# A change to a kernel

A Trainium2 kernel in raw Bass. Each change is traced through the code before it is run; then its result is given, and at the end why.

## The inputs

From the reference program:

~~~python
kernel_name = 'mk_hybrid_d1_jaxref_r8_0f6c97'
~~~

The reference program's inputs, by name, type and shape:

~~~text
L0_attn_a_x: float32 [8, 512, 128]
L0_attn_a_Wq: float32 [128, 16, 64]
L0_attn_a_Wk: float32 [128, 16, 64]
L0_attn_a_Wv: float32 [128, 16, 64]
L0_attn_a_Wo: float32 [16, 64, 128]
L0_attn_a_proj: float32 [64, 64]
L0_attn_a_W1: float32 [128, 512]
L0_attn_a_b1: float32 [512]
L0_attn_a_W2: float32 [512, 128]
L0_attn_a_b2: float32 [128]
L0_attn_a_ln1_g: float32 [128]
L0_attn_a_ln1_b: float32 [128]
L0_attn_a_ln2_g: float32 [128]
L0_attn_a_ln2_b: float32 [128]
L0_attn_b_wq: float32 [128, 128]
L0_attn_b_bq: float32 [128]
L0_attn_b_wk: float32 [128, 128]
L0_attn_b_bk: float32 [128]
L0_attn_b_wv: float32 [128, 128]
L0_attn_b_bv: float32 [128]
L0_attn_b_wo: float32 [128, 128]
L0_attn_b_bo: float32 [128]
L0_ffn_ln1_g: float32 [128]
L0_ffn_ln1_b: float32 [128]
L0_ffn_ln2_g: float32 [128]
L0_ffn_ln2_b: float32 [128]
L0_ffn_Wq: float32 [128, 128]
L0_ffn_Wk: float32 [128, 128]
L0_ffn_Wv: float32 [128, 128]
L0_ffn_Wo: float32 [128, 128]
L0_ffn_Wg: float32 [128, 8]
L0_ffn_W1: float32 [8, 128, 512]
L0_ffn_b1: float32 [8, 512]
L0_ffn_W2: float32 [8, 512, 128]
L0_ffn_b2: float32 [8, 128]
~~~

## The kernel

This version passes the check below. Parts that the changes do not touch are left out, as marked.

~~~python
import math
from contextlib import ExitStack
import numpy as np
import concourse.bass as bass
from concourse import mybir
F32 = mybir.dt.float32
BF16 = mybir.dt.bfloat16
ALU = mybir.AluOpType
ACT = mybir.ActivationFunctionType
AX = mybir.AxisListType
RMAX = bass.bass_isa.ReduceOp.max
P = 128
BATCHES, SEQ = 8, 512
QT = SEQ // P
TILES = BATCHES * QT
HEADS = 16
PH, PD, PM = 16, 64, 64
CH = PH * PM // P
# ... lines 19 to 21 left out
HD = P // HEADS
GROUPS = 4
GH = HEADS // GROUPS
STEPS = BATCHES * GROUPS
PARTS = 3
ROWS = HD * PARTS * PARTS
STACK = ROWS + PARTS
# ... lines 29 to 36 left out
    def sb(self, name, shape, dt=F32):
        return self.ctx.enter_context(self.nc.sbuf_tensor(name, shape, dt))
    def sem(self, name):
        self.sems.append(self.nc.alloc_semaphore(name))
        return self.sems[-1]
# ... lines 42 to 47 left out
def tile_of(buf, t):
    return flat(buf[:, bass.ds(t, 1), :])
def tiles_of(buf, b, n=QT):
    return buf[:, bass.ds(b * n, n), :]
class Norm:
# ... lines 53 to 63 left out
    def vector(self, dve, k, src, dst):
        self.measure(dve, k, src)
        return self.apply(dve, k, src, dst)
    def measure(self, dve, k, src):
        nc = self.nc
        for i in range(QT):
            last = nc.vector.bn_stats(self.stats[:, i, :], src[i])
# ... lines 71 to 76 left out
    def apply(self, dve, k, src, dst):
        dve.wait_ge(self.rstd_done, k + 1)
        dve.wait_ge(self.var_done, k + 1)
        for i in range(QT):
            last = self.nc.vector.tensor_scalar(dst[i], src[i], self.mv[:, i, 0:1], self.rstd[:, i:i + 1],
                                                ALU.subtract, ALU.mult)
# ... lines 83 to 88 left out
def build(nc, d, out, layers=3, probe=None):
    ctx = ExitStack()
    with ctx:
        st = Store(nc, ctx)
        ps = ctx.enter_context(nc.psum_tensor("ps", [P, 8, 512], F32))
# ... lines 94 to 99 left out
        with ExitStack() as rest:
            sm = Store(nc, rest)
            v_all = sm.sb("v_all", [P, TILES, P])
            ctx_all = sm.sb("ctx_all", [P, TILES, P])
            for layer in range(3):
                rope = layer == 1
                name = f"L{layer}"
                w = load_attention_weights(nc, d, c, name, rope, sm, layer)
                with ExitStack() as attention:
                    a = attention_memory(nc, Store(nc, attention), name)
                    attention_front(nc, name, rope, c, w, a, ps, x_res, y_all, v_all)
                    attention_main(nc, name, rope, c, a, ps, v_all, ctx_all)
                if rope:
# ... lines 113 to 149 left out
def load_x(nc, st, d, x_res):
    x_loaded = st.sem("x_loaded")
    xv = d["L0_attn_a_x"].rearrange("b (n p) e -> p (b n) e", p=P)
    with nc.Block() as block:
        @block.sync
        def _(sp):
            for b in range(BATCHES):
                sp.dma_start(x_res[:, b * QT:(b + 1) * QT, :], xv[:, b * QT:(b + 1) * QT, :]).then_inc(x_loaded, 16)
            sp.wait_ge(x_loaded, 16 * BATCHES)
def performer(nc, d, c, ps, x_res, y_all):
    with ExitStack() as mem:
        st = Store(nc, mem)
# ... lines 162 to 165 left out
def performer_weights(nc, st, d, c, ps):
# ... lines 167 to 178 left out
    rows = {}
    for n in ("b2", "ln1_g", "ln1_b", "ln2_g", "ln2_b"):
        w[n] = rows[n] = st.sb("a_" + n, [P, P])
    with ExitStack() as temp:
# ... lines 183 to 188 left out
        loaded = st.sem("a_w_loaded")
# ... lines 190 to 193 left out
        n_loads = 13 + len(rows)
        with nc.Block() as block:
            @block.sync
            def _(sp):
                def load(dst, src):
                    sp.dma_start(dst, src).then_inc(loaded, 16)
                sp.wait_ge(zeroed, 1)
# ... lines 201 to 211 left out
                for n, dst in rows.items():
                    load(dst[:], d["L0_attn_a_" + n].partition_broadcast(P))
                sp.wait_ge(loaded, 16 * n_loads)
# ... lines 215 to 219 left out
            def _(pe):
                pe.wait_ge(loaded, 16 * n_loads)
                nc.tensor.transpose(ps[:, 0, 0:P], projp[:], c["ident"][:]).then_inc(turned, 1)
                for i, src in enumerate((wq, wk, wv)):
                    for j in range(CH):
                        last = nc.tensor.transpose(ps[:, 1 + 2 * i + j // 4, (j % 4) * P:(j % 4 + 1) * P],
                                                   src[:, j * P:(j + 1) * P], c["ident"][:])
# ... lines 227 to 254 left out
def performer_keys(nc, st, c, w, ps, x_res, y_all):
# ... lines 256 to 263 left out
    yt = t.sb("k_yt", [P, 2, SEQ])
# ... lines 265 to 291 left out
    with nc.Block() as block:
        @block.vector
        def _(dve):
# ... lines 295 to 300 left out
            def batch(b, par, more):
                for i in range(QT):
                    n = b * QT + i
                    if i == 3 and more:
                        normalise(b + 1, 1 - par)
                    dve.wait_ge(dd_ready, n + 1)
                    nc.vector.tensor_reduce(tmax[:, par, i:i + 1], ps[:, 2:4, :].rearrange("p a b -> p (a b)"),
                                            AX.X, ALU.max).then_inc(max_done, 1)
                    dve.wait_ge(sq_ready, n + 1)
                    nc.vector.tensor_reduce(ssq[:, i % 2, :], sq[:, i % 2, :].rearrange("p (h k) -> p h k", h=PH),
                                            AX.X, ALU.add).then_inc(ssq_ready, 1)
                    dve.wait_ge(ssq_ready, n + 1)
                    if i == 0:
                        at(dve, g_ready, b)
                    nc.vector.scalar_tensor_tensor(
                        e[:, par, i, :].rearrange("p (h m) -> p h m", h=PH),
                        ssq[:, i % 2, :].rearrange("p (h o) -> p h o", o=1).to_broadcast([P, PH, PM]), -1.0 / 16,
                        ps[:, 2:4, :].rearrange("p a (h m) -> p (a h) m", m=PM), ALU.mult, ALU.add).then_inc(e_ready, 1)
                dve.wait_ge(max_done, b * QT + QT)
                nc.vector.reduce_max(bmax[:, par:par + 1], tmax[:, par, :], AX.X).then_inc(bmax_ready, 1)
            normalise(0, 0)
            batch(0, 0, True)
            with nc.vector.Fori(0, (BATCHES - 2) // 2) as u:
                for j in range(2):
                    batch(u * 2 + (1 + j), 1 - j, True)
            batch(BATCHES - 1, 1, False)
        @block.gpsimd
        def _(pool):
            def save_y(b, par):
                pool.wait_ge(y_ready, b + 1)
                nc.gpsimd.tensor_copy(tiles_of(y_all, b), ya[:, par, :, 0:P]).then_inc(y_saved, 1)
            def batch(b, par, more):
                if more:
                    norm.pool(pool, b + 1)
                    save_y(b + 1, 1 - par)
                pool.wait_ge(bmax_ready, b + 1)
                nc.gpsimd.tensor_tensor(gate[:, par:par + 1], c["minus"][0:1, :], c["minus"][0:1, :], ALU.mult)
                nc.gpsimd.partition_all_reduce(bpeak[:, par:par + 1], bmax[:, par:par + 1], P, RMAX).then_inc(peak_ready, 1)
                at(pool, exp_done, b)
                pool.wait_ge(peak_ready, b + 1)
                nc.gpsimd.tensor_tensor(nl[:, par:par + 1], bpeak[:, par:par + 1], c["minus"][:], ALU.mult).then_inc(nl_ready, 1)
                nc.gpsimd.tensor_copy(peak[:, bass.ds(b, 1)], bpeak[:, par:par + 1]).then_inc(peak_saved, 1)
            norm.pool(pool, 0)
            save_y(0, 0)
            batch(0, 0, True)
            with nc.gpsimd.Fori(0, (BATCHES - 2) // 2) as u:
                for j in range(2):
                    batch(u * 2 + (1 + j), 1 - j, True)
            batch(BATCHES - 1, 1, False)
        @block.scalar
        def _(act):
            def save_sums(b):
                act.wait_ge(g_ready, b + 2)
                flat_sums = flat(sums[:, bass.ds(b, 1), :])
                for i in range(3):
                    n = min(3, CH - 3 * i) * A
                    nc.scalar.copy(flat_sums[:, 3 * i * A:3 * i * A + n], ps[:, 4 + i, 0:n])
                nc.scalar.copy(flat(ysum[:, bass.ds(b, 1), :]), ps[:, 7, 0:A]).then_inc(g_saved, 1)
            def batch(b, par, before):
                act.wait_ge(yt_ps, b + 1)
                nc.scalar.copy(yt[:, par, :], ps[:, 7, :]).then_inc(yt_ready, 1)
                for i in range(QT):
                    n = b * QT + i
                    act.wait_ge(k_ready, n + 1)
                    at(act, ssq_ready, n - 1)
                    nc.scalar.activation(sq[:, i % 2, :], ps[:, 0:2, :].rearrange("p a b -> p (a b)"),
                                         ACT.Square).then_inc(sq_ready, 1)
                    if i == 1 and before:
                        save_sums(b - 1)
                act.wait_ge(nl_ready, b + 1)
                act.wait_ge(e_ready, b * QT + QT)
                whole = e[:, par, :, :].rearrange("p i f -> p (i f)")
                nc.scalar.activation(whole, whole, ACT.Exp, bias=nl[:, par:par + 1]).then_inc(exp_done, 1)
            act.sem_inc(exp_done, 1)
            act.sem_inc(g_saved, 1)
            batch(0, 0, False)
            with nc.scalar.Fori(0, (BATCHES - 2) // 2) as u:
                for j in range(2):
                    batch(u * 2 + (1 + j), 1 - j, True)
            batch(BATCHES - 1, 1, True)
            save_sums(BATCHES - 1)
        @block.tensor
        def _(pe):
# ... lines 384 to 397 left out
            def batch(b, par, before):
                pe.wait_ge(y_ready, b + 1)
                at(pe, g_saved, b)
                for i in range(QT):
                    last = nc.tensor.transpose(ps[:, 7, i * P:(i + 1) * P], ya[:, par, i, 0:P], c["ident"][:])
                last.then_inc(yt_ps, 1)
                pe.wait_ge(yt_ready, b + 1)
                for i in range(QT):
                    n = b * QT + i
                    tile = yt[:, par, i * P:(i + 1) * P]
                    at(pe, sq_ready, n)
                    for half in range(2):
                        last = nc.tensor.matmul(ps[:, half, :], tile, w["wk"][:, half * 512:(half + 1) * 512],
                                                start=True, stop=True)
                    last.then_inc(k_ready, 1)
                    at(pe, e_ready, n)
                    for half in range(2):
                        last = nc.tensor.matmul(ps[:, 2 + half, :], tile, w["wkp"][:, half * 512:(half + 1) * 512],
                                                start=True, stop=True)
                    last.then_inc(dd_ready, 1)
                    if i == 1 and before:
                        add_up(b - 1, 1 - par)
            pe.sem_inc(g_ready, 1)
            batch(0, 0, False)
            with nc.tensor.Fori(0, (BATCHES - 2) // 2) as u:
                for j in range(2):
                    batch(u * 2 + (1 + j), 1 - j, True)
            batch(BATCHES - 1, 1, True)
# ... lines 426 to 429 left out
def performer_queries(nc, st, c, w, k, ps, x_res, y_all):
# ... lines 431 to 435 left out
    yt = st.sb("q_yt", [P, SEQ])
# ... lines 437 to 452 left out
    o1t = st.sb("q_o1t", [P, SEQ])
    pos = st.sb("q_pos", [P, 2, SEQ])
    neg = st.sb("q_neg", [P, 2, SEQ])
    ht = st.sb("q_ht", [P, FC, SEQ])
# ... lines 457 to 510 left out
    def batches(eng, batch):
        for b in (-1, 0, 1):
            batch(b)
        with eng.Fori(2, BATCHES - 1) as b:
            batch(b)
        for b in (BATCHES - 1, BATCHES, BATCHES + 1):
            batch(b)
    def wide_row(name):
        return w[name][:].rearrange("p (o e) -> p o e", o=1).to_broadcast([P, QT, P])
    with nc.Block() as block:
        @block.gpsimd
        def _(pool):
            g = nc.gpsimd
            def batch(b):
                if is_batch(b + 1):
                    at(pool, yt_ps, b + 1)
                    g.tensor_copy(y[:], tiles_of(y_all, b + 1)).then_inc(y_ready, 1)
                if is_batch(b - 1):
                    norm1.pool(pool, b - 1)
                    pool.wait_ge(n1_ready, b)
                    g.tensor_tensor(r1[:], r1[:], wide_row("ln1_g"), ALU.mult).then_inc(g1_ready, 1)
                    pool.wait_ge(g1_ready, b)
                    at(pool, o1t_ps, b - 1)
                    g.tensor_tensor(o1[:], r1[:], wide_row("ln1_b"), ALU.add).then_inc(o1_ready, 1)
                    pool.wait_ge(o1_ready, b)
                    at(pool, f_ready, b - 1)
                    g.tensor_tensor(kept[:], o1[:], wide_row("b2"), ALU.add).then_inc(o1_kept, 1)
                if is_batch(b - 2):
                    norm2.pool(pool, b - 2)
                    pool.wait_ge(n2_ready, b - 1)
                    g.tensor_tensor(f2[:], f2[:], wide_row("ln2_g"), ALU.mult).then_inc(g2_ready, 1)
                    pool.wait_ge(g2_ready, b - 1)
                    g.tensor_tensor(f2[:], f2[:], wide_row("ln2_b"), ALU.add).then_inc(o2_ready, 1)
                    pool.wait_ge(o2_ready, b - 1)
                    g.tensor_tensor(gate[:], c["minus"][0:1, :], c["minus"][0:1, :], ALU.mult)
                    g.tensor_tensor(tiles_of(x_res, b - 2), tiles_of(x_res, b - 2), f2[:], ALU.add).then_inc(x_done, 1)
            pool.sem_inc(x_done, 1)
            batches(pool, batch)
        @block.vector
        def _(dve):
# ... lines 551 to 556 left out
            def exponent(n, i):
                if is_tile(n):
# ... lines 559 to 565 left out
                    v.tensor_tensor(e[:, i % 2, :].rearrange("p (h m) -> p h m", h=PH), dd,
                                    cc[:].rearrange("p (h o) -> p h o", o=1).to_broadcast([P, PH, PM]),
                                    ALU.subtract).then_inc(e_ready, 1)
# ... lines 569 to 573 left out
            def scale(n, i):
                if is_tile(n):
                    dve.wait_ge(spread, n + 1)
                    mine = qf[:, i % 2, :, :].rearrange("p c e -> p (c e)")
                    v.tensor_tensor(mine, mine, ps[:, 4:6, :].rearrange("p a b -> p (a b)"), ALU.mult).then_inc(scaled, 1)
            def keys_sums(b):
                v.tensor_scalar(es[:], flat(ysum[:, bass.ds(b, 1), :]), EPS_KERN, None, ALU.mult).then_inc(es_ready, 1)
                dve.wait_ge(es_ready, b + 1)
                at(dve, gt_ps, b)
                v.scalar_tensor_tensor(
                    gf[:], sums[:, bass.ds(b, 1), :].rearrange("p a (c e) -> p (a c) e", c=CH),
                    shift[:, bass.ds(b, 1)], es[:].rearrange("p (o e) -> p o e", o=1).to_broadcast([P, CH, A]),
                    ALU.mult, ALU.add).then_inc(gf_ready, 1)
                dve.wait_ge(gf_ready, b + 1)
                v.tensor_tensor(tiles_of(ksd, b, CH), w["mask"][:], gf[:, :, P:A].to_broadcast([P, CH, PH]),
# ... lines 589 to 602 left out
            def batch(b):
# ... lines 604 to 626 left out
                if is_batch(b - 1):
                    dve.wait_ge(out_ps, n)
                    at(dve, o1_ready, b - 1)
                    v.tensor_tensor(r1[:], tiles_of(y_all, b - 1),
# ... lines 631 to 653 left out
            v.tensor_scalar(shift[:], peak[:], gmax[:], None, ALU.subtract).then_inc(gap_ready, 1)
            dve.wait_ge(shift_ready, 1)
            dve.sem_inc(h_ready, 1)
            batches(dve, batch)
        @block.scalar
        def _(act):
# ... lines 660 to 675 left out
            def widen(n):
                if is_tile(n):
                    act.wait_ge(rec_ready, n + 1)
                    at(act, spread, n)
                    s.copy(wide[:].rearrange("p (h m) -> p h m", h=PH),
# ... lines 681 to 688 left out
            def batch(b):
                n = b * QT
                square(n)
                features(n - 1, 1)
                exponential(n, 0)
                widen(n - 1)
                elu_parts(b - 2, 0)
                square(n + 1)
                features(n, 0)
                exponential(n + 1, 1)
                widen(n)
                elu_parts(b - 2, 2)
                square(n + 2)
                features(n + 1, 1)
                if is_batch(b + 1):
                    act.wait_ge(gt_ps, b + 2)
                    s.copy(gt[:], ps[:, 0:2, :].rearrange("p a b -> p (a b)")).then_inc(gt_ready, 1)
                exponential(n + 2, 0)
                widen(n + 1)
                square(n + 3)
                if is_batch(b + 1):
                    act.wait_ge(yt_ps, b + 2)
                    s.copy(yt[:], ps[:, 7, :]).then_inc(yt_ready, 1)
                features(n + 2, 0)
                if is_batch(b + 1):
                    act.wait_ge(pv_ps, b + 2)
                    s.copy(flat(sums[:, bass.ds(b + 1, 1), 0:CH * P]),
                           ps[:, 0:2, :].rearrange("p a b -> p (a b)")).then_inc(pv_ready, 1)
                exponential(n + 3, 1)
                widen(n + 2)
                if is_batch(b - 1):
                    act.wait_ge(o1t_ps, b)
                    s.copy(o1t[:], ps[:, 7, :]).then_inc(o1t_ready, 1)
            act.wait_ge(gap_ready, 1)
            s.activation(shift[:], shift[:], ACT.Exp).then_inc(shift_ready, 1)
            batches(act, batch)
        @block.tensor
        def _(pe):
# ... lines 727 to 770 left out
            def denominators(b, n, i):
                if is_tile(n):
                    pe.wait_ge(qf_ready, n + 1)
                    pe.wait_ge(ksd_ready, b + 1)
                    ks = tiles_of(ksd, b, CH)
                    for j in range(CH):
                        last = nc.tensor.matmul(ps[:, 4, 0:PH], qf[:, i % 2, j, :], ks[:, j, :],
                                                start=j == 0, stop=j == CH - 1)
                    last.then_inc(den_ps, 1)
            def attend(b, n, i):
                if is_tile(n):
# ... lines 782 to 785 left out
                    pv = sums[:, bass.ds(b, 1), 0:CH * P].rearrange("p a (c e) -> p (a c) e", c=CH)
# ... lines 787 to 795 left out
            def batch(b):
# ... lines 797 to 839 left out
                if is_batch(b + 1):
                    before_fill(b, n + 3, 3)
                    pe.wait_ge(gt_ready, b + 2)
                    for h in range(PH):
                        r, j = (h % 2) * PM, h // 2
                        last = nc.tensor.matmul(ps[r:r + PM, j // 4, (j % 4) * P:(j % 4 + 1) * P],
                                                gt[:, h * PM:(h + 1) * PM], w["wvo"][:, h, :], start=True, stop=True)
                    last.then_inc(pv_ps, 1)
                denominators(b, n + 2, 2)
                attend(b, n + 1, 1)
                if is_batch(b - 1):
                    pe.wait_ge(o1_ready, b)
                    if is_batch(b + 1):
                        pe.wait_ge(yt_ready, b + 2)
                    elif is_batch(b - 2):
                        pe.wait_ge(f_ready, b - 1)
                    for i in range(QT):
                        last = nc.tensor.transpose(ps[:, 7, i * P:(i + 1) * P], o1[:, i, :], c["ident"][:])
                    last.then_inc(o1t_ps, 1)
            pe.sem_inc(down_ps, 1)
# ... lines 860 to 867 stand in the diff
    a["pt"] = st.sb(name + "_probs_t", [P, 4, 2, SEQ])
    a["ot"] = st.sb(name + "_out_t", [P, SEQ])
    a["mx"] = st.sb(name + "_row_max", [P, 2, GH * QT])
    a["mp"] = st.sb(name + "_max_parts", [GH * QT, 2, PARTS, P], BF16)
    a["mr"] = st.sb(name + "_max_rest", [GH * QT, P])
    a["rec"] = st.sb(name + "_recip_sum", [P, QT, GH, 1])
    a["y"] = st.sb(name + "_front_y", [P, QT, P])
    a["z"] = st.sb(name + "_front_z", [P, QT, P])
# ... lines 876 to 882 stand in the diff
        def _(dve):
            nc.vector.memset(a["ks"][64:P, :, :, :], 1.0)
            nc.vector.memset(a["vs"][:], 0.0).then_inc(constants, 1)
            dve.wait_ge(constants, 1)
            nc.vector.memset(a["vs"][:, :, :, :, HD:HD + 1], 1.0)
    return a
def load_attention_weights(nc, d, c, name, rope, st, layer):
    if layer == 2:
        return c["ffn"]
    w = {}
    pre = "L0_attn_b_w" if rope else "L0_ffn_W"
    loads = []
    def add(key, shape, src):
        w[key] = st.sb(f"{name}_{key}", shape)
        loads.append((w[key], src))
    def column(v):
        return v.rearrange("(p o) -> p o", o=1)
    for n in "qkvo":
        add("w" + n, [P, P], d[pre + n])
    if rope:
        add("cos", [P, SEQ], d["rope_cos"])
        add("sin", [P, SEQ], d["rope_sin"])
# ... lines 905 to 922 left out
    loaded = st.sem(name + "_w_loaded")
    turned = st.sem(name + "_b1_turned")
    n_loads = len(loads) + (4 if rope else 0)
    ps = st.ctx.enter_context(ExitStack())
    with nc.Block() as block:
        @block.sync
        def _(sp):
            for dst, src in loads:
                sp.dma_start(dst[:], src).then_inc(loaded, 16)
            if rope:
                for n in "qk":
                    pairs = d["L0_attn_b_b" + n].rearrange("(a two o) -> a two o", two=2, o=1)
                    dst = w["b" + n + "s"]
                    for half in range(2):
                        sp.dma_start(dst[half:P:2, :], pairs[:, 1 - half, :], allow_slow_non_contiguous=True).then_inc(loaded, 16)
            sp.wait_ge(loaded, 16 * n_loads)
        if rope:
            @block.vector
            def _(dve):
                dve.wait_ge(loaded, 16 * n_loads)
                for n in "qk":
                    src = w["w" + n][:].rearrange("p (a two) -> p a two", two=2)
                    dst = w["w" + n + "s"][:].rearrange("p (a two) -> p a two", two=2)
                    for half in range(2):
                        nc.vector.tensor_copy(dst[:, :, half], src[:, :, 1 - half])
        else:
            @block.tensor
            def _(pe):
                pe.wait_ge(loaded, 16 * n_loads)
                nc.tensor.transpose(c["ps"][:, 0, 0:EXPERTS * FC], w["b1r"][:], c["ident"][0:EXPERTS * FC, 0:EXPERTS * FC]).then_inc(turned, 1)
# ... lines 953 to 957 left out
def attention_front(nc, name, rope, c, w, a, ps, x_res, y_all, v_all):
    mem = ExitStack()
    st = Store(nc, mem)
    name += "f_"
    norm = Norm(st, c, name + "norm", 1e-5)
    norms = 1 if rope else 2
    y, z, ht, full, rest, parts = (a[n] for n in ("y", "z", "ht", "full", "rest", "parts"))
    if rope:
        z = y
    y_ready = st.sem(name + "y_ready")
    y_saved = st.sem(name + "y_saved")
    z_ready = st.sem(name + "z_ready")
    zt_ps = st.sem(name + "zt_in_psum")
    ht_ready = st.sem(name + "ht_ready")
    qk_ps = st.sem(name + "qk_in_psum")
    v_ps = st.sem(name + "v_in_psum")
    v_saved = st.sem(name + "v_saved")
    full_ready = st.sem(name + "qk_ready")
    turn_step = st.sem(name + "rope_step")
    part1 = st.sem(name + "part1_ready")
    rest_ready = st.sem(name + "rest_ready")
# ... lines 979 to 985 stand in the diff
            ys = [y[:, i, :] for i in range(QT)]
            zs = [z[:, i, :] for i in range(QT)]
            def measure_x(b):
                norm.measure(dve, b * norms, [tile_of(x_res, b * QT + i) for i in range(QT)])
            def norm_x(b, first=False):
                if not first:
                    dve.wait_ge(zt_ps if rope else y_saved, b)
                norm.apply(dve, b * norms, [tile_of(x_res, b * QT + i) for i in range(QT)],
                           ys).then_inc(z_ready if rope else y_ready, 1)
            def measure_y(b):
                dve.wait_ge(y_ready, b + 1)
                norm.measure(dve, b * 2 + 1, ys)
            def norm_y(b, first=False):
                if not first:
                    dve.wait_ge(zt_ps, b)
                norm.apply(dve, b * 2 + 1, ys, zs).then_inc(z_ready, 1)
            def rotate(b):
                dve.wait_ge(qk_ps, b + 1)
                for x in range(2):
                    bias, other = w["bq" if x == 0 else "bk"], w["bqs" if x == 0 else "bks"]
                    nc.vector.scalar_tensor_tensor(full[:, x, :], ps[:, 1 + x, :], bias[:, 0:1], w["cos"][:],
                                                   ALU.add, ALU.mult)
                    nc.vector.scalar_tensor_tensor(rest[:, x, :], ps[:, 4 + x, :], other[:, 0:1], w["sin"][:],
                                                   ALU.add, ALU.mult).then_inc(turn_step, 1)
                for x in range(2):
                    dve.wait_ge(turn_step, b * 2 + (x + 1))
                    nc.vector.tensor_tensor(full[:, x, :], full[:, x, :], rest[:, x, :], ALU.add).then_inc(full_ready, 1)
                dve.wait_ge(v_ps, b + 1)
                nc.vector.tensor_tensor(tiles_of(v_all, b), ps[:, 3, :].rearrange("p (i e) -> p i e", i=QT),
# ... lines 1015 to 1053 stand in the diff
                for i in range(norms):
                    norm.pool(pool, b * norms + i)
                    if i == 0 and not rope:
                        pool.wait_ge(y_ready, b + 1)
                        nc.gpsimd.tensor_copy(tiles_of(y_all, b), y[:]).then_inc(y_saved, 1)
            with nc.gpsimd.Fori(0, BATCHES) as b:
                rstd(b)
        @block.scalar
        def _(act):
# ... lines 1063 to 1069 stand in the diff
                else:
# ... lines 1071 to 1088 stand in the diff
                pe.wait_ge(z_ready, b + 1)
                for i in range(QT):
                    last = nc.tensor.transpose(ps[:, 0, i * P:(i + 1) * P], z[:, i, :], c["ident"][:])
                last.then_inc(zt_ps, 1)
                pe.wait_ge(ht_ready, b + 1)
                pe.wait_ge(full_ready, b * 2 + 1)
                for x, m in enumerate(("wq", "wk")):
                    last = nc.tensor.matmul(ps[:, 1 + x, :], w[m][:], ht[:], start=True, stop=True)
                    if rope:
                        last = nc.tensor.matmul(ps[:, 4 + x, :], w[m + "s"][:], ht[:], start=True, stop=True)
                last.then_inc(qk_ps, 1)
                pe.wait_ge(v_saved, b + 1)
                for i in range(QT):
                    last = nc.tensor.matmul(ps[:, 3, i * P:(i + 1) * P], ht[:, i * P:(i + 1) * P], w["wv"][:],
                                            start=True, stop=True)
# ... lines 1104 to 1120 stand in the diff
    st = Store(nc, ExitStack())
    name += "m_"
    qs, ks, vs, pt, ot, mx, mp, mr, rec = (a[n] for n in ("qs", "ks", "vs", "pt", "ot", "mx", "mp", "mr", "rec"))
    UNITS = 2 * QT
    MAXES = GH * QT
    OUT_BANK, MISC = 6, 7
    scale = HD ** -0.5
    loaded = [st.sem(f"{name}stacks_loaded{g}") for g in range(GROUPS)]
    m_loaded = [st.sem(f"{name}max_loaded{g}") for g in range(GROUPS)]
    s_ready = st.sem(name + "scores_ready")
    max_done = st.sem(name + "max_done")
    mt_ready = st.sem(name + "max_transposed")
    m_step = st.sem(name + "max_split_step")
    m_split = st.sem(name + "max_split")
    st_ready = st.sem(name + "scores_t_ready")
    exp_done = st.sem(name + "exp_done")
    vs_ready = st.sem(name + "v_ready")
    pv_done = st.sem(name + "pv_done")
    ot_ready = st.sem(name + "out_copied")
    ott_ready = st.sem(name + "out_transposed")
    rec_ready = st.sem(name + "recip_ready")
    ctx_done = st.sem(name + "ctx_done")
    def keys(i):
        return (i + 1) * P if causal else SEQ
    def first_query(kt):
        return kt * P if causal else 0
    def steps(eng, step):
        step(0, 0)
        with eng.Fori(0, BATCHES - 1) as b:
            for g in range(GROUPS):
                step(b * GROUPS + (g + 1), (g + 1) % GROUPS)
        for t in range(STEPS - 3, STEPS):
            step(t, t % GROUPS)
    def has(t, ahead):
        return not isinstance(t, int) or 0 <= t + ahead < STEPS
    with nc.Block() as block:
# ... lines 1157 to 1166 stand in the diff
                    sp.dma_start(qs[ROWS + i:ROWS + i + 1, g, :, :].rearrange("p h (i q) -> p (h i) q", i=QT),
                                 mp[:, g % 2, i, :]).then_inc(m_loaded[g], 16)
            for g in range(GROUPS):
                load(0, g)
            send_max(0, 0)
            with nc.sync.Fori(0, BATCHES - 1) as b:
                for g in range(GROUPS):
                    t = b * GROUPS + g
                    send_max(t + 1, (g + 1) % GROUPS)
                    sp.wait_ge(st_ready, (t + 1) * UNITS)
                    load(b + 1, g)
            for t in range(STEPS - GROUPS, STEPS - 1):
                send_max(t + 1, (t + 1) % GROUPS)
            for g in range(GROUPS):
                sp.wait_ge(m_loaded[g], 16 * PARTS * BATCHES)
        @block.gpsimd
        def _(pool):
            def v_stack(b, g, wait):
                if wait:
                    pool.wait_ge(pv_done, (b * GROUPS + (g - GROUPS + 1)) * QT)
                last = nc.gpsimd.tensor_copy(
                    vs[:, g, :, :, 0:HD],
                    tiles_of(v_all, b)[:, :, g * GH * HD:(g + 1) * GH * HD].rearrange("p i (h e) -> p i h e", h=GH))
# ... lines 1190 to 1192 left out
            with nc.gpsimd.Fori(0, BATCHES - 1) as b:
# ... lines 1194 to 1196 left out
        def _(dve):
            def maxima(s, g, u):
                i, h = u // GH, u % GH
# ... lines 1200 to 1203 left out
            def split_max(s, g):
# ... lines 1205 to 1209 left out
                p1, p2, p3 = (mp[:, g % 2, i, :] for i in range(PARTS))
                nc.vector.tensor_scalar(p1, m, -1.0, None, ALU.mult).then_inc(m_step, 1)
                dve.wait_ge(m_step, s * 3 + 1)
                nc.vector.scalar_tensor_tensor(mr[:], m, -1.0, p1, ALU.mult, ALU.subtract).then_inc(m_step, 1)
# ... lines 1214 to 1216 left out
                nc.vector.tensor_tensor(p3, mr[:], p2, ALU.subtract).then_inc(m_split, 1)
            def sent_before(s, g):
                if isinstance(s, int):
                    return 16 * PARTS * ((s - 2) // GROUPS + 1)
                return (s - (2 + (g - 2) % GROUPS)) * (16 * PARTS // GROUPS) + 16 * PARTS
            def context(t, g):
                dve.wait_ge(ott_ready, t + 2)
                o = ps[:, MISC, :].rearrange("p (i h e) -> p i h e", i=QT, h=GH)
                nc.vector.reciprocal(rec[:], o[:, :, :, HD:HD + 1]).then_inc(rec_ready, 1)
                dve.wait_ge(rec_ready, t + 1)
                dst = ctx_all[:, bass.ds(t - g, QT), g * GH * HD:(g + 1) * GH * HD].rearrange("p i (h e) -> p i h e", h=GH)
                nc.vector.tensor_tensor(dst, o[:, :, :, 0:HD], rec[:].to_broadcast([P, QT, GH, HD]), ALU.mult).then_inc(ctx_done, 1)
# ... lines 1229 to 1237 left out
            dve.sem_inc(ctx_done, 1)
# ... lines 1239 to 1245 left out
        @block.scalar
        def _(act):
            def exponential(t, g, u):
                kt, q0 = u // 2, first_query(u // 2)
                act.wait_ge(st_ready, t * UNITS + (u + 1))
                at(act, pv_done, t * QT + (kt - 1))
                nc.scalar.activation(pt[:, u % 4, :, q0:SEQ], ps[:, 2 + 2 * (u % 2):4 + 2 * (u % 2), q0:SEQ],
                                     ACT.Exp, scale=scale).then_inc(exp_done, 1)
            def copy_out(t):
                act.wait_ge(pv_done, (t + 1) * QT)
                act.wait_ge(ott_ready, t + 1)
                nc.scalar.copy(ot[:], ps[:, OUT_BANK, :]).then_inc(ot_ready, 1)
            def step(t, g):
                for u in range(UNITS):
                    exponential(t, g, u)
                    if u == 1 and has(t, -1):
                        copy_out(t - 1)
            steps(nc.scalar, step)
            copy_out(STEPS - 1)
        @block.tensor
        def _(pe):
# ... lines 1267 to 1273 stand in the diff
                                        start=True, stop=not causal)
                if causal:
                    last = nc.tensor.matmul(ps[:, u % 2, i * P:(i + 1) * P], c["identb"][:], c["after_q"][:],
                                            start=False, stop=True)
                last.then_inc(s_ready, 1)
            def turn_max(s, g):
                pe.wait_ge(max_done, (s + 1) * MAXES)
                at(pe, ctx_done, s - 1)
                nc.tensor.transpose(ps[0:MAXES, MISC, 0:P], mx[:, g % 2, :], c["ident"][:]).then_inc(mt_ready, 1)
            def second_pass(t, g, u, b_count):
                kt, q0 = u // 2, first_query(u // 2)
                if u == 0:
                    pe.wait_ge(m_loaded[g], b_count * (16 * PARTS))
                at(pe, exp_done, t * UNITS + (u - 1))
                for n in range(2):
                    h = 2 * (u % 2) + n
                    bank = 2 + 2 * (u % 2) + n
                    last = nc.tensor.matmul(ps[:, bank, q0:SEQ], ks[0:STACK, g, h, kt * P:(kt + 1) * P],
                                            qs[0:STACK, g, h, q0:SEQ], start=True, stop=not causal)
                    if causal:
# ... lines 1294 to 1296 left out
            def values(t, g, kt):
# ... lines 1298 to 1302 left out
                for h in range(GH):
                    last = nc.tensor.matmul(ps[32 * h:32 * h + 32, OUT_BANK, q0:SEQ], vs[:, g, kt, h, :],
                                            pt[:, 2 * (kt % 2) + h // 2, h % 2, q0:SEQ],
# ... lines 1306 to 1332 left out
            pe.sem_inc(ott_ready, 1)
# ... lines 1334 to 1348 left out
def attention_back(nc, name, c, w, ps, x_res, ctx_all):
    mem = ExitStack()
    st = Store(nc, mem)
    name += "b_"
    cs = st.sb(name + "ctx", [P, QT, P])
    ct = st.sb(name + "ctx_t", [P, SEQ])
# ... lines 1355 to 1361 left out
    with nc.Block() as block:
        @block.gpsimd
        def _(pool):
            nc.gpsimd.tensor_copy(cs[:], tiles_of(ctx_all, 0)).then_inc(cs_ready, 1)
            with nc.gpsimd.Fori(1, BATCHES) as b:
                pool.wait_ge(ct_ps, b)
                nc.gpsimd.tensor_copy(cs[:], tiles_of(ctx_all, b)).then_inc(cs_ready, 1)
        @block.tensor
        def _(pe):
            with nc.tensor.Fori(0, BATCHES) as b:
# ... lines 1372 to 1382 left out
        def _(act):
            with nc.scalar.Fori(0, BATCHES) as b:
                act.wait_ge(ct_ps, b + 1)
                nc.scalar.copy(ct[:], ps[:, 0, :]).then_inc(ct_ready, 1)
        @block.vector
        def _(dve):
            dve.sem_inc(sub_ready, 1)
            with nc.vector.Fori(0, BATCHES) as b:
# ... lines 1391 to 1395 left out
                nc.vector.tensor_tensor(tiles_of(x_res, b), tiles_of(x_res, b), sub[:], ALU.add).then_inc(x_done, 1)
# ... lines 1397 to 1399 left out
def experts(nc, name, d, c, w, ps, x_res, y_all, ctx_all, out):
    mem = ExitStack()
    st = Store(nc, mem)
# ... lines 1403 to 1405 left out
    ct = st.sb(name + "ctx_t", [P, SEQ])
    x2 = st.sb(name + "x2", [P, QT, P])
    z = st.sb(name + "z", [P, QT, P])
    xt = st.sb(name + "xt", [P, 2, SEQ])
    acc = st.sb(name + "acc", [P, 2, QT, P])
    gate = st.sb(name + "gate", [P, 2, QT, EXPERTS])
    gt = st.sb(name + "gate_t", [EXPERTS, SEQ])
    ht = st.sb(name + "ht", [P, 2, FC, SEQ])
# ... lines 1414 to 1450 left out
    def batches(eng, batch):
        with eng.Fori(0, (BATCHES - 2) // 2) as u:
            for j in range(2):
                batch(u * 2 + j, j, True)
        batch(BATCHES - 2, 0, True)
        batch(BATCHES - 1, 1, False)
    with nc.Block() as block:
        @block.gpsimd
        def _(pool):
            nc.gpsimd.tensor_copy(cs[:], tiles_of(ctx_all, 0)).then_inc(cs_ready, 1)
            norm.pool(pool, 0)
            with nc.gpsimd.Fori(1, BATCHES) as b:
                pool.wait_ge(ct_ps, b)
                nc.gpsimd.tensor_copy(cs[:], tiles_of(ctx_all, b)).then_inc(cs_ready, 1)
                norm.pool(pool, b)
        @block.tensor
        def _(pe):
# ... lines 1468 to 1519 left out
            def batch(b, par, more):
                for e in range(EXPERTS):
                    n = b * EXPERTS + e
                    if more and e < EXPERTS:
                        prepare(b + 1, 1 - par, e)
                    if e + 1 < EXPERTS:
                        up(b, par, e + 1, n + 1)
                    elif more:
                        up(b + 1, 1 - par, 0, n + 1)
                    down(e, n)
            pe.sem_inc(down_ps, 1)
# ... lines 1531 to 1533 left out
            batches(nc.tensor, batch)
        @block.scalar
        def _(act):
            def prepare(b, par, slot):
                if slot == 0:
                    act.wait_ge(ct_ps, b + 1)
                    nc.scalar.copy(ct[:], ps[:, 0, :]).then_inc(ct_ready, 1)
# ... lines 1541 to 1547 left out
                if slot == 6:
                    act.wait_ge(gt_ps, b + 1)
                    nc.scalar.copy(gt[:], ps[0:EXPERTS, 1, :]).then_inc(gt_ready, 1)
# ... lines 1551 to 1556 left out
            def batch(b, par, more):
                for e in range(EXPERTS):
                    if more:
                        prepare(b + 1, 1 - par, e)
                    if e + 1 < EXPERTS or more:
                        gelu((e + 1) % EXPERTS, b * EXPERTS + (e + 1))
# ... lines 1563 to 1565 left out
            batches(nc.scalar, batch)
        @block.vector
        def _(dve):
# ... lines 1569 to 1571 left out
            def choose(b, par):
# ... lines 1573 to 1579 left out
                for j, (src, pick) in enumerate(((lg, pick1), (left, pick2))):
                    step(v.tensor_reduce(top[:, j, :], src[:], AX.X, ALU.max))
                    step(v.tensor_tensor(eq[:], src[:], per_token(top[:, j, :]), ALU.is_equal))
# ... lines 1583 to 1587 left out
                v.tensor_tensor(gap[:], top[:, 0, :], top[:, 1, :], ALU.subtract).then_inc(gap_ready, 1)
# ... lines 1589 to 1596 left out
            def prepare(b, par, slot):
                if slot == 1:
                    dve.wait_ge(o_ps, b + 1)
                    v.tensor_tensor(x2[:], tiles_of(y_all, b), ps[:, 1, :].rearrange("p (i e) -> p i e", i=QT),
# ... lines 1601 to 1605 left out
                if slot == 7:
# ... lines 1607 to 1610 left out
                    v.tensor_tensor(acc[:, par, :, :], acc[:, par, :, :], tiles_of(x_res, b), ALU.add).then_inc(acc_ready, 1)
# ... lines 1612 to 1623 left out
            def batch(b, par, more):
                for e in range(EXPERTS):
                    if more:
                        prepare(b + 1, 1 - par, e)
                    add(b, par, e, b * EXPERTS + e)
            dve.sem_inc(added, 2)
            for slot in range(SLOTS):
                prepare(0, 0, slot)
            batches(nc.vector, batch)
        if out is not None:
            out_v = out.rearrange("b (i p) e -> p b i e", p=P)
            @block.sync
            def _(sp):
                with nc.sync.Fori(0, BATCHES) as b:
                    sp.wait_ge(added, b * EXPERTS + (EXPERTS + 2))
                    sp.dma_start(out_v[:, bass.ds(b, 1), :, :].rearrange("p a i e -> p (a i) e"),
                                 tiles_of(x_res, b)).then_inc(stored, 16)
                sp.wait_ge(stored, 16 * BATCHES)
# ... lines 1642 to 1649 left out
def tables():
# ... lines 1651 to 1653 left out
    inv_freq = (np.float32(1) / np.float32(10000) ** (np.arange(0, HD, 2, dtype=np.float32) / np.float32(HD)))
    angle = np.arange(SEQ, dtype=np.float32)[None, :] * inv_freq.astype(np.float32)[:, None]
    cos, sin = np.cos(angle).astype(np.float32), np.sin(angle).astype(np.float32)
    rows = np.arange(P)
    t["rope_cos"] = np.ascontiguousarray(cos[(rows % HD) // 2])
    t["rope_sin"] = np.ascontiguousarray(sin[(rows % HD) // 2] * np.where(rows % 2, 1, -1)[:, None].astype(np.float32))
# ... lines 1660 to 1662 left out
def kernel(**inputs):
# ... lines 1664 to 1668 left out
    for n, a in given.items():
        arrays[f"in_{n}"] = a
        d[n] = nc.dram_tensor(f"in_{n}", a.shape, mybir.dt.from_np(a.dtype), kind="ExternalInput").ap()
    out = nc.dram_tensor("out_x", (BATCHES, SEQ, P), F32, kind="ExternalOutput").ap()
# ... lines 1673 to 1675 left out
~~~

## The check

Each version is built for the chip and then run in the instruction-level simulator with its race detector on. The run must end, and the outputs must be finite and agree with the reference within bounds. A version can fail by a data race, a semaphore race, a deadlock, NaN or inf, wrong values, a read of memory that it has not written, or a refusal by the build. The simulator fills memory that was never written with NaN and refuses most reads of bytes that still belong to an earlier tile. The race detector takes semaphore waits and drains, with what follows from them, as order. Queue order serves between TensorE's matmuls and transposes, except in the row-tile case below; on another engine it does not order a compute instruction's write after an earlier compute instruction's read, whatever the distance. It also counts as data races, when nothing orders them, two engines on one PSUM bank and 32-partition quadrant, reads included; two matmuls from different row tiles of one tiling mode into one bank and quadrant; and two Pool instructions in which different Q7 cores both read or both write the same 16 partitions, the cores being counted from each operand's start partition. A wait on an engine's compute instruction covers its earlier compute instructions. Most reads of SBUF or PSUM bytes last written under another tensor's name are refused, padding included.

## Change 1, to the kernel above

~~~diff
--- before.py
+++ after.py
@@ -860,8 +860,8 @@
             batches(pe, batch)
 def attention_memory(nc, st, name):
     a = {}
-    a["q_dram"] = nc.dram_tensor(name + "_q_stacks", [BATCHES, P, PARTS, PARTS, SEQ], BF16, kind="Internal").ap()
-    a["k_dram"] = nc.dram_tensor(name + "_k_stacks", [BATCHES, P, PARTS, PARTS, SEQ], BF16, kind="Internal").ap()
+    a["q_dram"] = nc.dram_tensor(name + "_q_stacks", [BATCHES, P, PARTS, SEQ], BF16, kind="Internal").ap()
+    a["k_dram"] = nc.dram_tensor(name + "_k_stacks", [BATCHES, PARTS, P, PARTS, SEQ], BF16, kind="Internal").ap()
     a["qs"] = st.sb(name + "_q_stack", [P, GROUPS, GH, SEQ], BF16)
     a["ks"] = st.sb(name + "_k_stack", [P, GROUPS, GH, SEQ], BF16)
     a["vs"] = st.sb(name + "_v_stack", [P, GROUPS, QT, GH, 32])
@@ -876,7 +876,7 @@
     a["ht"] = st.sb(name + "_front_ht", [P, SEQ])
     a["full"] = st.sb(name + "_front_qk", [P, 2, SEQ])
     a["rest"] = st.sb(name + "_front_rest", [P, 2, SEQ])
-    a["parts"] = st.sb(name + "_front_parts", [P, 2, PARTS, SEQ], BF16)
+    a["parts"] = st.sb(name + "_front_parts", [P, 2, 2, PARTS, SEQ], BF16)
     constants = st.sem(name + "_stack_constants")
     with nc.Block() as block:
         @block.vector
@@ -979,7 +979,7 @@
     part2 = st.sem(name + "part2_ready")
     part3 = st.sem(name + "part3_ready")
     sent = st.sem(name + "stacks_sent")
-    SENDS = 2 * PARTS
+    SENDS = 1 + PARTS
     with nc.Block() as block:
         @block.vector
         def _(dve):
@@ -1015,39 +1015,45 @@
                                         w["bv"][:].rearrange("p (o e) -> p o e", o=1).to_broadcast([P, QT, P]),
                                         ALU.add).then_inc(v_saved, 1)
                 dve.wait_ge(full_ready, b * 2 + 3)
-            def second_part(b):
+            def second_part(b, par):
                 for x in range(2):
                     dve.wait_ge(part1, b * 2 + (x + 1))
-                    nc.vector.tensor_tensor(rest[:, x, :], full[:, x, :], parts[:, x, 0, :], ALU.subtract).then_inc(rest_ready, 1)
-            def third_part(b):
+                    nc.vector.tensor_tensor(rest[:, x, :], full[:, x, :], parts[:, par, x, 0, :], ALU.subtract).then_inc(rest_ready, 1)
+            def third_part(b, par):
                 for x in range(2):
                     dve.wait_ge(part2, b * 2 + (x + 1))
-                    nc.vector.tensor_tensor(parts[:, x, 2, :], rest[:, x, :], parts[:, x, 1, :], ALU.subtract).then_inc(part3, 1)
+                    nc.vector.tensor_tensor(parts[:, par, x, 2, :], rest[:, x, :], parts[:, par, x, 1, :],
+                                            ALU.subtract).then_inc(part3, 1)
                 dve.wait_ge(part3, b * 2 + 2)
             if rope:
                 dve.sem_inc(full_ready, 1)
                 dve.sem_inc(v_saved, 1)
+            dve.sem_inc(rest_ready, 1)
             measure_x(0)
             norm_x(0, True)
             if not rope:
                 measure_y(0)
                 norm_y(0, True)
-            with nc.vector.Fori(0, BATCHES - 1) as b:
+            def batch(b, par):
                 measure_x(b + 1)
                 if rope:
                     rotate(b)
                     norm_x(b + 1)
-                    second_part(b)
+                    second_part(b, par)
                 else:
                     norm_x(b + 1)
                     measure_y(b + 1)
-                    second_part(b)
+                    second_part(b, par)
                     norm_y(b + 1)
-                third_part(b)
+                third_part(b, par)
+            with nc.vector.Fori(0, BATCHES // 2 - 1) as u:
+                for par in range(2):
+                    batch(u * 2 + par, par)
+            batch(BATCHES - 2, 0)
             if rope:
                 rotate(BATCHES - 1)
-            second_part(BATCHES - 1)
-            third_part(BATCHES - 1)
+            second_part(BATCHES - 1, 1)
+            third_part(BATCHES - 1, 1)
         @block.gpsimd
         def _(pool):
             def rstd(b):
@@ -1063,7 +1069,7 @@
             if not rope:
                 act.sem_inc(full_ready, 1)
                 act.sem_inc(v_saved, 1)
-            with nc.scalar.Fori(0, BATCHES) as b:
+            def batch(b, par):
                 act.wait_ge(zt_ps, b + 1)
                 if rope:
                     nc.scalar.copy(ht[:], ps[:, 0, :]).then_inc(ht_ready, 1)
@@ -1071,18 +1077,22 @@
                     nc.scalar.activation(ht[:], ps[:, 0, :], ACT.Identity, bias=w["ln1_b"][:, 0:1],
                                          scale=w["ln1_g"][:, 0:1]).then_inc(ht_ready, 1)
                     act.wait_ge(qk_ps, b + 1)
-                    act.wait_ge(sent, b * (16 * SENDS) + 1)
+                    act.wait_ge(rest_ready, b * 2 + 1)
                     for x in range(2):
                         nc.scalar.copy(full[:, x, :], ps[:, 1 + x, :]).then_inc(full_ready, 1)
-                    act.wait_ge(v_ps, b + 1)
-                    nc.scalar.copy(tiles_of(v_all, b), ps[:, 3, :].rearrange("p (i e) -> p i e", i=QT)).then_inc(v_saved, 1)
                 act.wait_ge(sent, b * (16 * SENDS) + 1)
                 for x in range(2):
                     act.wait_ge(full_ready, b * 2 + (x + 2))
-                    nc.scalar.copy(parts[:, x, 0, :], full[:, x, :]).then_inc(part1, 1)
+                    nc.scalar.copy(parts[:, par, x, 0, :], full[:, x, :]).then_inc(part1, 1)
+                if not rope:
+                    act.wait_ge(v_ps, b + 1)
+                    nc.scalar.copy(tiles_of(v_all, b), ps[:, 3, :].rearrange("p (i e) -> p i e", i=QT)).then_inc(v_saved, 1)
                 for x in range(2):
-                    act.wait_ge(rest_ready, b * 2 + (x + 1))
-                    nc.scalar.copy(parts[:, x, 1, :], rest[:, x, :]).then_inc(part2, 1)
+                    act.wait_ge(rest_ready, b * 2 + (x + 2))
+                    nc.scalar.copy(parts[:, par, x, 1, :], rest[:, x, :]).then_inc(part2, 1)
+            with nc.scalar.Fori(0, BATCHES // 2) as u:
+                for par in range(2):
+                    batch(u * 2 + par, par)
         @block.tensor
         def _(pe):
             with nc.tensor.Fori(0, BATCHES) as b:
@@ -1104,17 +1114,20 @@
                 last.then_inc(v_ps, 1)
         @block.sync
         def _(sp):
-            sp.sem_inc(sent, 1)
-            with nc.sync.Fori(0, BATCHES) as b:
-                sp.wait_ge(part1, b * 2 + 2)
-                sp.wait_ge(part2, b * 2 + 2)
-                sp.wait_ge(part3, b * 2 + 2)
-                for j in range(PARTS):
-                    sp.dma_start(a["q_dram"][bass.ds(b, 1), :, :, j, :].rearrange("a r i t -> (a r) i t"),
-                                 parts[:, 0, :, :]).then_inc(sent, 16)
-                    sp.dma_start(a["k_dram"][bass.ds(b, 1), :, j, :, :].rearrange("a r i t -> (a r) i t"),
-                                 parts[:, 1, :, :]).then_inc(sent, 16)
-            sp.wait_ge(sent, 16 * SENDS * BATCHES + 1)
+            sp.sem_inc(sent, 16 * SENDS + 1)
+            with nc.sync.Fori(0, BATCHES // 2) as u:
+                for par in range(2):
+                    b = u * 2 + par
+                    sp.wait_ge(part1, b * 2 + 2)
+                    sp.wait_ge(part2, b * 2 + 2)
+                    sp.wait_ge(part3, b * 2 + 1)
+                    sp.dma_start(a["q_dram"][bass.ds(b, 1), :, :, :].rearrange("a d i t -> (a d) i t"),
+                                 parts[:, par, 0, :, :]).then_inc(sent, 16)
+                    sp.wait_ge(part3, b * 2 + 2)
+                    for i in range(PARTS):
+                        sp.dma_start(a["k_dram"][bass.ds(b, 1), :, :, i, :].rearrange("a j d t -> d (a j) t"),
+                                     parts[:, par, 1, :, :]).then_inc(sent, 16)
+            sp.wait_ge(sent, 16 * SENDS * (BATCHES + 1) + 1)
     st.clear()
     mem.close()
 def attention_main(nc, name, causal, c, a, ps, v_all, ctx_all):
@@ -1157,10 +1170,13 @@
         @block.sync
         def _(sp):
             def load(b, g):
-                for stack, dram in ((qs, a["q_dram"]), (ks, a["k_dram"])):
-                    src = dram[bass.ds(b, 1), g * GH * HD:(g + 1) * GH * HD, :, :, :].rearrange(
-                        "a (h e) i j t -> (a e i j) h t", h=GH)
-                    sp.dma_start(stack[0:ROWS, g, :, :], src).then_inc(loaded[g], 16)
+                mine = slice(g * GH * HD, (g + 1) * GH * HD)
+                for j in range(PARTS):
+                    rows = slice(j * HD * PARTS, (j + 1) * HD * PARTS)
+                    sp.dma_start(qs[rows, g, :, :], a["q_dram"][bass.ds(b, 1), mine, :, :].rearrange(
+                        "a (h e) i t -> (a e i) h t", h=GH)).then_inc(loaded[g], 16)
+                    sp.dma_start(ks[rows, g, :, :], a["k_dram"][bass.ds(b, 1), j, mine, :, :].rearrange(
+                        "a (h e) i t -> (a e i) h t", h=GH)).then_inc(loaded[g], 16)
             def send_max(s, g):
                 sp.wait_ge(m_split, s + 1)
                 for i in range(PARTS):
@@ -1267,7 +1283,7 @@
             def first_pass(s, g, u, b_count):
                 i, h = u // GH, u % GH
                 if u == 0:
-                    pe.wait_ge(loaded[g], b_count * 32)
+                    pe.wait_ge(loaded[g], b_count * (2 * PARTS * 16))
                 at(pe, max_done, s * MAXES + (u - 1))
                 q = qs[0:ROWS, g, h, i * P:(i + 1) * P]
                 last = nc.tensor.matmul(ps[:, u % 2, 0:keys(i)], q, ks[0:ROWS, g, h, 0:keys(i)],
~~~

### Trace

1. Hunks in the diff's order.
- `q_dram` becomes [8, 128, 3, 512] and `k_dram` [8, 3, 128, 3, 512].
- `parts` becomes [P, 2, 2, 3, 512] BF16, with a new leading `par` index.
- `SENDS` goes from 6 to 4.
- DVE: `second_part` and `third_part` take `par`, `rest_ready` gets an initial 1, and the loop is unrolled by two.
- Act: the loop is unrolled by two. The `full` overwrite waits on `rest_ready` instead of `sent`, the V copy moves after part 1, and the `rest_ready` thresholds rise by one.
- SP front: `sent` starts at 65, with one q send and three k sends per batch. The last threshold is 577.
- SP main: `load` issues six DMAs per group, in three row ranges.
- PE main: the `loaded[g]` threshold becomes 96 per batch.

2. DRAM layout and values. The q send gives `q_dram[b,d,i,t]` = part i of q. The k send for each i writes `"a j d t -> d (a j) t"` from `parts[:, par, 1, :, :]`, so `k_dram[b,j,d,i,t]` = part j for every i.
In `load`, block j fills rows 24j to 24j+23 (HD = 8, PARTS = 3). Row e*3+i of the block holds q part i and k part j, so all nine products occur once per e. The last block ends at 72 = ROWS. The row order differs from before, but both stacks share it. Shapes agree: k destination [128, 3, 512] against source [128, 3, 512], and load destination [24, 4, 512] against (1·8·3, 4, 512). The a and j strides merge. The values are right.

3. `loaded[g]`: six DMAs of 16 make 96, and `b_count * (2 * PARTS * 16)` is 96 at b_count 1. `load(b + 1, g)` is issued only after `sp.wait_ge(st_ready, (t + 1) * UNITS)`, which follows the PE's wait for the previous 96. Two batches of one group are therefore never in flight together on `loaded[g]`. This closes.

4. DVE loop trips. u = 0..2 runs batches 0 to 5 with par 0, 1. Then `batch(6, 0)` runs, and 7 is finished with par 1. Act and SP run u = 0..3, so batch 7 also has par 1. Slots agree across the three engines.

5. `rest_ready`: it starts at 1, and batch b adds two, so x = 0 of batch b brings 2b+2 and x = 1 brings 2b+3. Act waits for `b * 2 + (x + 2)`, which is 2b+2 and 2b+3. These match.
Before overwriting `full` in the non-rope case it waits for 2b+1, which means both subtractions of batch b-1 have read `full`. Act's own earlier read of `full` was followed by `part1`, for which DVE waited before that subtraction, so that read is covered too. At b = 0 the initial 1 passes, with nothing to protect.

6. Can `rest` be overwritten early now? `third_part` waits for `part2` of each x, which covers Act's read, and ends with `dve.wait_ge(part3, b * 2 + 2)`, which covers its own reads. The next write to `rest` comes after. In rope, `rotate(b+1)` writes `full` after the same `third_part`, whose `part2` wait follows Act's wait on `rest_ready`. That closes the write after DVE's read of `full`.

7. Does moving the V copy make a cycle? PE batch b needs `v_saved` at b+1, which is the initial 1 plus b copies. Act's part 1 of batch b needs `full_ready` from its own copies and `sent` from earlier batches only. `v_ps` of batch b comes after `qk_ps` of batch b and `v_saved` of b-1. Nothing waits forward.

8. SP sends: `part3` at 2b+1 means DVE's x = 0 third part is done, so the q send reads finished bytes. With `part2` at 2b+2 and `part1` at 2b+2, all three q parts are present. The k sends wait for `part3` at 2b+2. Sources are ready.

9. `sent`, by hand. SP begins with 65. Batch 0 sends add 64 for a total of 129, batch 1 gives 193, and the eighth gives 577, which equals `16 * SENDS * (BATCHES + 1) + 1`. Act's wait is `b * 64 + 1`.
- b = 0: 1.
- b = 1: 65, met by the initial increment. Slot 1 is unused, so that is correct.
- b = 2: 129, meant to say that batch 0's four sends out of slot 0 have finished.

Can anything else supply those 64? Batch 1's sends increment the same `sent`. SP issues them after `part1` >= 4, `part2` >= 4 and `part3` >= 3. Act gives `part1` and `part2` of batch 1 having waited only for 65. DVE gives `part3` from `part2`. No line on SP waits for `sent` between batch 0's sends and batch 1's.
So up to eight DMAs, 128 increments, may be in flight on one semaphore while Act waits for 64 of them.

10. Does the queue order close this? All are issued from SP, on one HWDGE row. The Trainium skill's DMA page says completion is not FIFO per issuing engine, because each DMA's engines finish independently. It also says a wait on a shared semaphore can pass before the earlier DMA has fully landed, since a later DMA's increments fill the count; it asks for one semaphore per in-flight slot.
For example, the initial 65, plus 63 of batch 0's 64 increments, plus 1 from an engine that has finished its share of batch 1's q send, gives 129 while one engine of the fourth batch 0 send still reads `parts[:, 0, 1, :, :]`. Act then passes and writes `parts[:, 0, 0, 0, :]` and soon `parts[:, 0, 1, 0, :]`. The suspicion does not close.

11. Was this so before? The old threshold at batch b was 96b+1, and batch b's sends needed `part1` written after it. Only batch b-1's six DMAs could be outstanding, so the threshold needed every increment issued so far. The double buffering removes that property. At a middle trip, b = 4, the threshold is 257: sends of batches 0 to 2 give 257, and batch 3's may already be counted. The fault repeats in both rope and non-rope layers, starting with layer 0. The last SP wait, 577, needs all increments and is sound.

12. Space: `parts` grows by 2·3·512·2 = 6144 bytes per partition. The full total cannot be formed from the printed lines.

13. Weighing. The arithmetic, layout, thresholds and `rest` and `full` ordering hold. The fault is the `sent` wait from batch 2 on, which different sets of DMA increments can satisfy. The resulting overwrite of `parts` under a reading DMA is its consequence, so the ambiguous wait is the likelier first report, with a data race next. Typical timing might finish batch 0's sends long before batch 1's start, but no wait requires it. The forecast is a semaphore race on `sent` in the first attention front.

Verdict before the run: it fails with a semaphore race (chance of passing: 12 in 100).

### Result

The version failed with a semaphore race.

~~~text
SemaphoreRace: Activation (I-3805) waits for semaphore $123 L0f_stacks_sent >= 129, which can be met by SP (I-3919) (incremented it to 81), SP (I-3925) (incremented it to 97), SP (I-3930) (incremented it to 113), SP (I-3935) (incremented it to 129) and also by SP (I-3951) (incremented it to 145), SP (I-3957) (incremented it to 161), SP (I-3962) (incremented it to 177), SP (I-3967) (incremented it to 193): on hardware the wait may pass after either.
~~~

## Trying a fix

Steps 9 to 11 found this. The message is the b = 2 wait on `sent` for 129: batch 0's four sends reach 81 to 129, and batch 1's four, shown at 145 to 193, can replace them. Each `parts` slot needs its own semaphore.

~~~diff
--- before.py
+++ after.py
@@ -979,5 +979,5 @@
     part2 = st.sem(name + "part2_ready")
     part3 = st.sem(name + "part3_ready")
-    sent = st.sem(name + "stacks_sent")
+    sent = [st.sem(f"{name}stacks_sent{par}") for par in range(2)]
     SENDS = 1 + PARTS
     with nc.Block() as block:
@@ -1081,5 +1081,5 @@
                     for x in range(2):
                         nc.scalar.copy(full[:, x, :], ps[:, 1 + x, :]).then_inc(full_ready, 1)
-                act.wait_ge(sent, b * (16 * SENDS) + 1)
+                act.wait_ge(sent[par], (b - par) * (8 * SENDS) + 1)
                 for x in range(2):
                     act.wait_ge(full_ready, b * 2 + (x + 2))
@@ -1115,5 +1115,6 @@
         @block.sync
         def _(sp):
-            sp.sem_inc(sent, 16 * SENDS + 1)
+            for par in range(2):
+                sp.sem_inc(sent[par], 1)
             with nc.sync.Fori(0, BATCHES // 2) as u:
                 for par in range(2):
@@ -1123,10 +1124,11 @@
                     sp.wait_ge(part3, b * 2 + 1)
                     sp.dma_start(a["q_dram"][bass.ds(b, 1), :, :, :].rearrange("a d i t -> (a d) i t"),
-                                 parts[:, par, 0, :, :]).then_inc(sent, 16)
+                                 parts[:, par, 0, :, :]).then_inc(sent[par], 16)
                     sp.wait_ge(part3, b * 2 + 2)
                     for i in range(PARTS):
                         sp.dma_start(a["k_dram"][bass.ds(b, 1), :, :, i, :].rearrange("a j d t -> d (a j) t"),
-                                     parts[:, par, 1, :, :]).then_inc(sent, 16)
-            sp.wait_ge(sent, 16 * SENDS * (BATCHES + 1) + 1)
+                                     parts[:, par, 1, :, :]).then_inc(sent[par], 16)
+            for par in range(2):
+                sp.wait_ge(sent[par], 8 * SENDS * BATCHES + 1)
     st.clear()
     mem.close()
~~~

For b = 2u + par, Act waits for 64u + 1, every increment issued so far on that slot. SP issues the slot's next sends only after `part1` written behind this wait, so no later DMA can fill the count. Each semaphore ends at 257. The double buffering stays. The new risks are one more semaphore per front, arithmetic on the loop value, and a second fault in the changed loads that the first run never reached. Chance of passing: 87 in 100.

The patched version passed the check.

The run confirms that one semaphore per `parts` slot removes the race on `sent` and that nothing else in the check was hiding behind it; the patched version was not run on a chip. The patch cures the fault. It keeps the double buffering, and sends from both slots may still be in flight together. It gives up one more semaphore in each front. A wait on SP for the earlier batch's sends before it issues the next batch's would also order the increments, but it would keep the sends of the two slots from being in flight together.

## Why change 1 failed

The deciding rule is about increments that a wait for a count did not mean to count. Such an increment is safe when it is ordered after the wait, or after the increments that the wait counted. The next batch's sends are ordered after neither: the `part1` and `part2` for which SP waits before them are given by Activation before it reaches this wait, and SP waits for no completion between the two batches. The Trainium skill's DMA page asks for one semaphore per in-flight slot.

Before the change, `parts` had one slot, so the next batch's sends could be issued only after Activation had passed its wait and refilled that slot.

By that page a chip would be exposed too: Activation could overwrite a slot that a DMA still reads. That corruption was not run.

The trace in hindsight. Steps 9 to 11 decided it and hold: the threshold at the third batch, the sends of two batches in flight together, the lack of FIFO completion, and the protection that the single slot gave before. Step 13 also ranked the reports rightly, with the ambiguous wait ahead of the data race that follows from it.

Step 3 leans on the PE's order of first and second passes, which is partly left out. The patched version keeps the layout of the sends, the six loads per group and the `rest_ready` wait before `full` is rewritten, and it passed with them, so the run bears out steps 2, 3 and 5 as far as the check reaches. No second fault showed.

To carry over. When a DMA source buffer goes from one slot to two, check whether the wait that frees a slot can be met by the other slot's completions. If DMAs from both slots can be in flight, give each slot its own semaphore and count.
